# A change to a kernel

A Trainium2 kernel in Tile for eight cores. Each change is traced through the code before it is run; then its result is given, and at the end why.

## The inputs

From the reference program:

~~~python
kernel_name = 'mk_decoder_preln_d1_seqx_r4_095a4c'
~~~

The reference program's inputs, by name, type and shape, before any split over the cores:

~~~text
x: bfloat16 [4, 1024, 256]
ctx_1024: bfloat16 [4, 77, 256]
L0_attn_qkv_w: bfloat16 [768, 256]
L0_attn_qkv_b: bfloat16 [768]
L0_attn_out_w: bfloat16 [256, 256]
L0_attn_out_b: bfloat16 [256]
L0_xattn_Wq: bfloat16 [256, 256]
L0_xattn_bq: bfloat16 [256]
L0_xattn_Wk: bfloat16 [256, 256]
L0_xattn_bk: bfloat16 [256]
L0_xattn_Wv: bfloat16 [256, 256]
L0_xattn_bv: bfloat16 [256]
L0_xattn_Wo: bfloat16 [256, 256]
L0_xattn_bo: bfloat16 [256]
L0_ffn_W_router: bfloat16 [256, 8]
L0_ffn_b_router: bfloat16 [8]
L0_ffn_W1: bfloat16 [8, 256, 1024]
L0_ffn_b1: bfloat16 [8, 1024]
L0_ffn_W2: bfloat16 [8, 1024, 256]
L0_ffn_b2: bfloat16 [8, 256]
~~~

## The kernel

This version passes the check below.

~~~python
import ml_dtypes
import numpy as np
import concourse.bass as bass
from concourse import mybir
from concourse.kernels.custom_comms.mesh import tile_mesh_allgather_device
from contextlib import ExitStack
BF = mybir.dt.bfloat16
F32 = mybir.dt.float32
AF = mybir.ActivationFunctionType
OP = mybir.AluOpType
AX = mybir.AxisListType
D, H, DH = 256, 16, 16
S, SQ, CTX = 1024, 512, 77
NE, FF = 8, 1024
I32 = mybir.dt.int32
PSUM = bass.MemoryType.PSUM
CHUNKS = ((0, 256), (256, 256))
def input_shard_spec():
    return {
        "x": (("core_a", "core_b"), None, None),
        "ctx_1024": (("core_a", "core_b"), None, None),
    }
def _tables():
    il = np.arange(128)
    q = np.zeros((128, SQ))
    kown = np.zeros((128, SQ))
    koth = np.zeros((2, 128, SQ))
    for j in range(4):
        for qb in range(4):
            sl = slice(128 * qb, 128 * qb + 128)
            q[32 * j + 16 + qb, sl] = 1
            q[32 * j + 20 + qb, sl] = 1
            q[32 * j + 24 + qb, sl] = il
            for lb in range(4):
                kl = slice(128 * lb, 128 * lb + 128)
                for tab, dist in ((kown, lb - qb), (koth[0], lb + 4 - qb), (koth[1], lb - 4 - qb)):
                    s = np.sign(dist)
                    tab[32 * j + 16 + qb, kl] = -4 * 128 * abs(dist)
                    tab[32 * j + 20 + qb, kl] = -4 * s * il
                    tab[32 * j + 24 + qb, kl] = 4 * s
        kown[32 * j + 28 : 32 * j + 30] = 1
        koth[:, 32 * j + 28 : 32 * j + 30] = 1
    slope = np.zeros((128, 4))
    for t in range(4):
        for j in range(4):
            slope[32 * j + 16 : 32 * j + 28, t] = 0.5 ** (4 * t + j)
            slope[32 * j + 28 : 32 * j + 32, t] = 1
    dist = np.abs(il[:, None] - il[None, :]).astype(np.float32)
    selb = np.zeros((128, 128))
    for j in range(4):
        selb[32 * j + 16, 32 * j : 32 * j + 32] = 1
    return q, kown, koth, slope, dist, selb
def kernel(tc, ins, outs):
    nc = tc.nc
    ins = {k: v[:] for k, v in ins.items()}
    out = outs[0][:].rearrange("b s d -> (b s) d")
    bf = lambda a: np.ascontiguousarray(a).astype(ml_dtypes.bfloat16)
    tq, tko, tkx, tslope, tdist, tselb = _tables()
    c_id = nc.inline_tensor(bf(np.eye(128)), name="c_id")
    c_q = nc.inline_tensor(bf(tq), name="c_q")
    c_ko = nc.inline_tensor(bf(tko), name="c_ko")
    c_kx = nc.inline_tensor(bf(tkx), name="c_kx")
    c_sl = nc.inline_tensor(tslope.astype(np.float32), name="c_sl")
    c_selb = nc.inline_tensor(bf(tselb), name="c_selb")
    def nosync(a, b):
        tc.add_manual_dep(a.ins, b.ins.name, mybir.DependencyInfo(mybir.DependencyClass.NoSync, mybir.DependencyReason.DATA), reason="order")
    def sync(a, b):
        tc.add_manual_dep(a.ins, b.ins.name, mybir.DependencyInfo(mybir.DependencyClass.Sync, mybir.DependencyReason.DATA), reason="order")
    with ExitStack() as es:
        cst = es.enter_context(tc.tile_pool(name="cst", bufs=1))
        wk = es.enter_context(tc.tile_pool(name="wk", bufs=2))
        pp = es.enter_context(tc.tile_pool(name="pp", bufs=8))
        ps2 = es.enter_context(tc.tile_pool(name="ps2", bufs=3, space=PSUM))
        ps1 = es.enter_context(tc.tile_pool(name="ps1", bufs=1, space=PSUM))
        def C(shape, dt, name):
            return cst.tile(shape, dt, name=name)
        def big(shape, dt, name):
            return ps2.tile(shape, dt, name=name, tag="sp")
        def pt(shape, dt, name):
            return ps1.tile(shape, dt, name=name, tag="ps1")
        def order(insts):
            for a, b in zip(insts, insts[1:]):
                nosync(b, a)
        xt = C([128, 8, D], BF, "xt")
        wqkv = C([128, 6, D], BF, "wqkv")
        ident = C([128, 128], BF, "ident")
        qtab = C([128, SQ], BF, "qtab")
        ktab = C([128, 2, SQ], BF, "ktab")
        slope = C([128, 4], F32, "slope")
        x = ins["x"]
        half = nc.sync.snap(nc.sync.partition_id() % 2)
        order([
            nc.sync.dma_start(xt[:, 0:4, :], x[0, bass.ds(half * 512, 512), :].rearrange("(t p) d -> p t d", p=128)),
            nc.sync.dma_start(xt[:, 4:8, :], x[0, bass.ds((1 - half) * 512, 512), :].rearrange("(t p) d -> p t d", p=128)),
            nc.sync.dma_start(ktab[:, 1, :], c_kx[bass.ds(half, 1)].rearrange("o p s -> p (o s)")),
        ])
        order([
            nc.scalar.dma_start(ident[:], c_id[:]),
            nc.scalar.dma_start(wqkv[:], ins["L0_attn_qkv_w"].rearrange("(i p) d -> p i d", p=128)),
            nc.scalar.dma_start(qtab[:], c_q[:]),
            nc.scalar.dma_start(ktab[:, 0, :], c_ko[:]),
        ])
        rq = C([128, 128], BF, "rq")
        nc.vector.memset(rq[0:32, :], 0.0)
        qb = ins["L0_attn_qkv_b"].rearrange("(t j w e) -> t j w e", t=4, j=4, w=3)
        disti = C([128, 128], I32, "disti")
        dist = C([128, 128], F32, "dist")
        order([
            nc.gpsimd.iota(disti[:], [[1, 128]], base=0, channel_multiplier=-1),
            nc.gpsimd.dma_start(rq[0:4, :].rearrange("t (j e) -> t j e", j=4)[:, :, 0:16], qb[:, :, 0, :]),
            nc.gpsimd.dma_start(slope[:], c_sl[:]),
            nc.gpsimd.dma_start(rq[4:8, :].rearrange("t (j e) -> t j e", j=4)[:, :, 0:16], qb[:, :, 2, :]),
        ])
        di = nc.vector.scalar_tensor_tensor(dist[:], disti[:], -1.0, disti[:], OP.mult, OP.max)
        wqT = C([128, 2, H, 32], BF, "wqT")
        wkT = C([128, 2, H, 32], BF, "wkT")
        wvT = C([128, 2, H, DH], BF, "wvT")
        vaug = C([128, 8, H, 32], BF, "vaug")
        nc.gpsimd.memset(wqT[:, :, :, 16:32], 0.0)
        nc.gpsimd.memset(wkT[:, :, :, 16:32], 0.0)
        nc.gpsimd.memset(vaug[:, :, :, 16:32], 1.0)
        def rsqrt(mv, n, tag):
            v = wk.tile([128, n], F32, name=tag + "v", tag="rs_v")
            y = wk.tile([128, n], F32, name=tag + "y", tag="rs_y")
            a = wk.tile([128, n], F32, name=tag + "a", tag="rs_a")
            u = wk.tile([128, n], F32, name=tag + "u", tag="rs_u")
            nc.vector.tensor_scalar(v[:], mv[:, :, 1], 1e-5, None, OP.add)
            nc.vector.tensor_scalar(y[:].bitcast(I32), v[:].bitcast(I32), -0.5, 1597463007.0, OP.mult, OP.add)
            nc.vector.tensor_scalar(a[:], v[:], -0.5, None, OP.mult)
            for _ in range(2):
                nc.vector.tensor_tensor(u[:], y[:], y[:], OP.mult)
                nc.vector.tensor_tensor(u[:], u[:], a[:], OP.mult)
                nc.vector.scalar_tensor_tensor(y[:], u[:], 1.5, y[:], OP.add, OP.mult)
            return y
        def layernorm(src, n, name, ps, norm, evac, dstT):
            st = wk.tile([128, n, 6], F32, name=name + "_st", tag="ln_st")
            mv = wk.tile([128, n, 2], F32, name=name + "_mv", tag="ln_mv")
            for i in range(n):
                nc.vector.bn_stats(st[:, i, :], src(i))
            for i in range(n):
                nc.vector.bn_aggr(mv[:, i, :], st[:, i, :])
            rs = rsqrt(mv, n, name)
            if "s" in norm:
                nb = wk.tile([128, n], F32, name=name + "_nb", tag="ln_nb")
                nc.vector.scalar_tensor_tensor(nb[:], mv[:, :, 0], -1.0, rs[:], OP.mult, OP.mult)
            xn = wk.tile([128, n, D], BF, name=name + "_xn", tag="ln_xn")
            p = ps([128, 2, n * 128], BF, name + "_T")
            for i in range(n):
                if norm[i] == "v":
                    nc.vector.tensor_scalar(xn[:, i, :], src(i), mv[:, i, 0:1], rs[:, i : i + 1], OP.subtract, OP.mult)
                else:
                    nc.scalar.activation(xn[:, i, :], src(i), AF.Identity, bias=nb[:, i : i + 1], scale=rs[:, i : i + 1])
                for c in range(2):
                    nc.tensor.transpose(p[:, c, 128 * i : 128 * i + 128], xn[:, i, 128 * c : 128 * c + 128], ident[:])
            w = n * 128 // len(evac)
            for j, e in enumerate(evac):
                (nc.vector.tensor_copy if e == "v" else nc.scalar.copy)(dstT[:, :, w * j : w * j + w], p[:, :, w * j : w * j + w])
            return xn
        ex = C([128, H, 128], BF, "ex")
        def ex_heads(t):
            for h in range(4 * t, 4 * t + 4):
                nc.scalar.activation(ex[:, h, :], dist[:], AF.Exp, scale=-(0.5**h))
        ex_heads(0)
        for c in range(2):
            p = big([128, 6 * 128], BF, "wT")
            for i in range(6):
                nc.tensor.transpose(p[:, 128 * i : 128 * i + 128], wqkv[:, i, 128 * c : 128 * c + 128], ident[:])
            pv = p[:].rearrange("p (h w e) -> p h w e", h=H, w=3)
            nc.scalar.copy(wqT[:, c, :, 0:16], pv[:, :, 0, :])
            nc.scalar.copy(wkT[:, c, :, 0:16], pv[:, :, 1, :])
            nc.scalar.copy(wvT[:, c], pv[:, :, 2, :])
        qcol = C([128, 4], F32, "qcol")
        vcolb = C([128, 4], BF, "vcolb")
        p = pt([128, 32], BF, "rqT")
        nc.tensor.transpose(p[:], rq[0:32, :], ident[0:32, 0:32])
        nc.scalar.copy(qcol[:], p[:, 0:4])
        nc.scalar.copy(vcolb[:], p[:, 4:8])
        qT = C([128, 4, SQ], BF, "qT")
        kT = C([128, 4, 2, 512], BF, "kT")
        xnT = C([128, 2, S], BF, "xnT")
        def prep_q(t, lo=0, n=512, ps=None):
            p = (ps or pt)([128, n], F32, "qp")
            for c in range(2):
                nc.tensor.matmul(p[:], wqT[:, c, 4 * t : 4 * t + 4, :].rearrange("p h e -> p (h e)"), xnT[:, c, lo : lo + n], start=c == 0, stop=c == 1)
            nc.vector.scalar_tensor_tensor(qT[:, t, lo : lo + n], p[:], qcol[:, t : t + 1], qtab[:, lo : lo + n], OP.add, OP.add)
        def prep_k(t, hf, lo=0, n=512, ps=None):
            p = (ps or pt)([128, n], F32, "kp")
            for c in range(2):
                nc.tensor.matmul(p[:], wkT[:, c, 4 * t : 4 * t + 4, :].rearrange("p h e -> p (h e)"), xnT[:, c, 512 * hf + lo : 512 * hf + lo + n], start=c == 0, stop=c == 1)
            nc.vector.scalar_tensor_tensor(kT[:, t, hf, lo : lo + n], ktab[:, hf, lo : lo + n], slope[:, t : t + 1], p[:], OP.mult, OP.add)
        def prep_v(kb, ps=None, cp=None):
            p = (ps or pt)([128, 2, 256], F32, "vp")
            for i in range(2):
                for c in range(2):
                    nc.tensor.matmul(p[:, i, :], xnT[:, c, 128 * (kb + i) : 128 * (kb + i) + 128], wvT[:, c].rearrange("p h e -> p (h e)"), start=c == 0, stop=c == 1)
            (cp or nc.vector.tensor_copy)(vaug[:, kb : kb + 2, :, 0:16], p[:].rearrange("p i (h e) -> p i h e", h=H))
        layernorm(lambda i: xt[:, i, :], 4, "ln1a", big, "vvss", "vs", xnT[:, :, 0:512])
        prep_q(0, 0, 256, big)
        prep_k(0, 0, 0, 256, big)
        prep_k(0, 0, 256, 256, big)
        prep_v(0, big, nc.scalar.copy)
        prep_v(2, pt, nc.scalar.copy)
        layernorm(lambda i: xt[:, 4 + i, :], 4, "ln1b", pt, "ssss", "sv", xnT[:, :, 512:1024])
        warm = C([128, 512], BF, "warm")
        nc.vector.memset(warm[:], 1.0)
        wps = ps1.tile([128, 512], F32, name="wps", tag="acc")
        for _ in range(16):
            nc.tensor.matmul(wps[:], warm[:, 0:128], warm[:], start=True, stop=True)
        rows = C([128, 128], BF, "rows")
        nc.vector.memset(rows[:], 0.0)
        selb = C([128, 128], BF, "selb")
        outb1 = C([1, D], BF, "outb1")
        brb = C([128, NE], BF, "brb")
        bo1 = C([1, D], BF, "bo1")
        woutr = C([128, 2, D], BF, "woutr")
        xw = {n: C([128, 2, D], BF, "x" + n) for n in ("Wq", "Wk", "Wv", "Wo")}
        ctxr = C([CTX, D], BF, "ctxr")
        wrt = C([128, 2, NE], BF, "wrt")
        b2t = C([NE, D], BF, "b2t")
        ones1 = C([1, 128], BF, "ones1")
        nc.gpsimd.memset(ones1[:], 1.0)
        w1 = C([128, NE, 2, FF], BF, "w1")
        w2 = C([128, NE, 8, D], BF, "w2")
        def late_loads(after):
            ld = [
                (selb[:], c_selb[:]),
                (woutr[:], ins["L0_attn_out_w"].rearrange("(c p) d -> p c d", p=128)),
                (xw["Wo"][:], ins["L0_xattn_Wo"].rearrange("(c p) d -> p c d", p=128)),
                (ctxr[:], ins["ctx_1024"][0]),
                (xw["Wk"][:], ins["L0_xattn_Wk"].rearrange("(c p) d -> p c d", p=128)),
                (xw["Wq"][:], ins["L0_xattn_Wq"].rearrange("(c p) d -> p c d", p=128)),
                (xw["Wv"][:], ins["L0_xattn_Wv"].rearrange("(c p) d -> p c d", p=128)),
                (rows[0:64, :], ins["L0_ffn_b1"].rearrange("e (c f) -> (e c) f", f=128)),
            ]
            ld += [(rows[64 + 2 * i : 66 + 2 * i, :], ins["L0_xattn_" + n].rearrange("(c f) -> c f", f=128)) for i, n in enumerate(("bq", "bk", "bv"))]
            ld += [
                (outb1[:], ins["L0_attn_out_b"].partition_broadcast(1)),
                (bo1[:], ins["L0_xattn_bo"].partition_broadcast(1)),
                (brb[:], ins["L0_ffn_b_router"].partition_broadcast(128)),
                (wrt[:], ins["L0_ffn_W_router"].rearrange("(c p) e -> p c e", p=128)),
                (b2t[:], ins["L0_ffn_b2"]),
            ]
            for e in range(NE):
                ld.append((w1[:, e], ins["L0_ffn_W1"][e].rearrange("(c p) f -> p c f", p=128)))
                ld.append((w2[:, e], ins["L0_ffn_W2"][e].rearrange("(c p) d -> p c d", p=128)))
            prev = None
            for d, s in ld:
                a = nc.sync.dma_start(d, s)
                sync(a, after)
                if prev is not None:
                    nosync(a, prev)
                prev = a
        woT = C([128, 4, 2, 128], BF, "woT")
        xWoT = C([128, 2, D], BF, "xWoT")
        gT = C([128, 2, CTX], BF, "gT")
        kbr = C([1, CTX], BF, "kbr")
        vo = C([CTX, D], BF, "vo")
        outr = C([1, D], BF, "outr")
        cols = C([128, 72], F32, "cols")
        colsb = C([128, 72], BF, "colsb")
        b1c = lambda e, f: cols[:, e * 8 + f : e * 8 + f + 1]
        bqc = lambda c: colsb[:, 64 + c : 65 + c]
        bkc = lambda c: colsb[:, 66 + c : 67 + c]
        bvc = lambda c: colsb[:, 68 + c : 69 + c]
        def late_weights():
            wop = C([128, 2, 4, 4, 32], BF, "wop")
            nc.gpsimd.memset(wop[:], 0.0)
            for c in range(2):
                nc.gpsimd.tensor_copy(wop[:, c, :, :, 0:16], woutr[:, c, :].rearrange("p (t j e) -> p t j e", t=4, j=4))
            for t in range(4):
                p = pt([128, 256], BF, "wT2")
                for i in range(2):
                    nc.tensor.transpose(p[:, 128 * i : 128 * i + 128], wop[:, i, t].rearrange("p j e -> p (j e)"), ident[:])
                nc.vector.tensor_copy(woT[:, t].rearrange("p c o -> p (c o)"), p[:])
                yield
            p = pt([1, D], F32, "obp")
            for t in range(4):
                nc.tensor.matmul(p[:], vcolb[:, t : t + 1], woT[:, t].rearrange("p c o -> p (c o)"), start=t == 0, stop=t == 3)
            nc.vector.tensor_tensor(outr[:], p[:], outb1[:], OP.add)
            yield
            p = pt([128, 128], BF, "rowsT")
            nc.tensor.transpose(p[:], rows[:], ident[:])
            nc.vector.tensor_copy(cols[:], p[:, 0:72])
            nc.vector.tensor_copy(colsb[:], p[:, 0:72])
            yield
            p = pt([128, 2, 256], BF, "wT2")
            for c in range(2):
                for i in range(2):
                    nc.tensor.transpose(p[:, c, 128 * i : 128 * i + 128], xw["Wo"][:, i, 128 * c : 128 * c + 128], ident[:])
            nc.vector.tensor_copy(xWoT[:], p[:])
            yield
            ctxT = C([128, 2, CTX], BF, "ctxT")
            p = pt([128, 2, CTX + 1], BF, "ctxp")
            for c in range(2):
                nc.tensor.transpose(p[:, c, 0:CTX], ctxr[:, 128 * c : 128 * c + 128], ident[0:CTX, 0:CTX])
            nc.vector.tensor_copy(ctxT[:], p[:, :, 0:CTX])
            yield
            mT = C([128, 2, D], BF, "mT")
            nT = C([128, 2, D], BF, "nT")
            uvec = C([128, 2], BF, "uvec")
            wvec = C([128, 2], F32, "wvec")
            for lw, rw, dst in ((xw["Wk"], xw["Wq"], mT), (xw["Wv"], xWoT, nT)):
                p = pt([128, 2, D], F32, "mp")
                for a in range(2):
                    for c in range(2):
                        nc.tensor.matmul(p[:, a, :], lw[:, c, 128 * a : 128 * a + 128], rw[:, c, :], start=c == 0, stop=c == 1)
                nc.vector.tensor_copy(dst[:], p[:])
                yield
            p = pt([128, 4], F32, "up")
            for a in range(2):
                for c in range(2):
                    nc.tensor.matmul(p[:, a : a + 1], xw["Wk"][:, c, 128 * a : 128 * a + 128], bqc(c), start=c == 0, stop=c == 1)
            for a in range(2):
                for c in range(2):
                    nc.tensor.matmul(p[:, 2 + a : 3 + a], xw["Wq"][:, c, 128 * a : 128 * a + 128], bkc(c), start=c == 0, stop=c == 1)
            nc.vector.tensor_copy(uvec[:], p[:, 0:2])
            nc.vector.tensor_copy(wvec[:], p[:, 2:4])
            yield
            p = pt([128, 2, CTX], F32, "gp")
            for a in range(2):
                for c in range(2):
                    nc.tensor.matmul(p[:, a, :], mT[:, c, 128 * a : 128 * a + 128], ctxT[:, c, :], start=c == 0, stop=c == 1)
            for a in range(2):
                nc.vector.tensor_scalar(gT[:, a, :], p[:, a, :], wvec[:, a : a + 1], None, OP.add)
            yield
            p = pt([1, CTX], F32, "kbp")
            for c in range(2):
                nc.tensor.matmul(p[:], uvec[:, c : c + 1], ctxT[:, c, :], start=c == 0, stop=c == 1)
            nc.vector.tensor_copy(kbr[:], p[:])
            yield
            c2 = C([1, D], BF, "c2")
            p = pt([1, D], F32, "c2p")
            for c in range(2):
                nc.tensor.matmul(p[:], bvc(c), xWoT[:, c, :], start=c == 0, stop=c == 1)
            nc.vector.tensor_tensor(c2[:], p[:], bo1[:], OP.add)
            yield
            p = pt([CTX, D], F32, "vop")
            for c in range(2):
                nc.tensor.matmul(p[:], ctxT[:, c, :], nT[:, c, :], start=c == 0, stop=False)
            nc.tensor.matmul(p[:], ones1[:, 0:CTX], c2[:], start=False, stop=True)
            nc.vector.tensor_copy(vo[:], p[:])
            yield
        attT = C([128, 4, SQ], BF, "attT")
        chain = [None]
        def pe_block(insts):
            if chain[0] is not None:
                nosync(insts[0], chain[0])
            chain[0] = insts[-1]
        def attention(q0, Q, hooks):
            nk = 512 // Q
            nb = 8 // nk
            batches = [(t, b) for t in range(4) for b in range(nb)]
            live = {}
            accs = {}
            def scores(n):
                t, b = batches[n]
                sps = [big([128, 2, nk, Q], F32, "sp") for _ in range(2)]
                mm = []
                for kk in range(nk):
                    kb = b * nk + kk
                    for j in range(4):
                        r = 32 * j
                        mm.append(nc.tensor.matmul(sps[j // 2][:, j % 2, kk, :], kT[r : r + 32, t, kb // 4, 128 * (kb % 4) : 128 * (kb % 4) + 128], qT[r : r + 32, t, q0 : q0 + Q], start=True, stop=True, skip_group_check=True))
                pe_block(mm)
                live[n] = sps
            def exps(n):
                t, b = batches[n]
                out = []
                for pr, sp in enumerate(live[n]):
                    pe = pp.tile([128, 2, nk, Q], BF, name="pe")
                    a = nc.scalar.activation(pe[:], sp[:], AF.Exp, scale=0.25)
                    for kk in range(nk):
                        kb = b * nk + kk
                        o = 128 * kb - q0
                        if 0 <= o < Q:
                            h0 = 4 * t + 2 * pr
                            nc.gpsimd.tensor_tensor(pe[:, :, kk, o : o + 128], pe[:, :, kk, o : o + 128], ex[:, h0 : h0 + 2, :], OP.mult)
                    out.append(pe)
                live[n] = out
                return a
            def pv(n):
                t, b = batches[n]
                if b == 0:
                    accs[t] = ps1.tile([128, Q], F32, name="acc", tag="acc")
                acc = accs[t]
                pes = live.pop(n)
                mm = []
                for kk in range(nk):
                    kb = b * nk + kk
                    for j in range(4):
                        mm.append(nc.tensor.matmul(acc[32 * j : 32 * j + 32, :], vaug[:, kb, 4 * t + j, :], pes[j // 2][:, j % 2, kk, :], start=kb == 0, stop=kb == 7, skip_group_check=True))
                pe_block(mm)
                if b == nb - 1:
                    finish(t)
            def finish(t):
                acc = accs.pop(t)
                oraw = wk.tile([128, Q], BF, name="oraw")
                nc.vector.tensor_copy(oraw[:], acc[:])
                lb = pt([128, Q], F32, "lb")
                nc.tensor.matmul(lb[:], selb[:], oraw[:], start=True, stop=True)
                rl = wk.tile([128, Q], F32, name="rl")
                nc.vector.tensor_scalar(rl[:], lb[:], 1e-30, 0.0, OP.subtract, OP.max)
                nc.vector.reciprocal(rl[:], rl[:])
                nc.vector.tensor_tensor(attT[:, t, q0 : q0 + Q], oraw[:], rl[:], OP.mult)
            scores(0)
            for n in range(len(batches)):
                if n + 1 < len(batches):
                    scores(n + 1)
                a = exps(n)
                if n >= 1:
                    pv(n - 1)
                for f in hooks.get(n, ()):
                    f(a)
            pv(len(batches) - 1)
        res = C([128, 4, D], F32, "res")
        wm = C([128, 4, NE], F32, "wm")
        xn3T = C([128, 2, SQ], BF, "xn3T")
        def middle(q0, Q, ps):
            tts = range(q0 // 128, (q0 + Q) // 128)
            nt = len(tts)
            for tt in tts:
                p = ps([128, 256], F32, "op")
                for t in range(4):
                    nc.tensor.matmul(p[:], attT[:, t, 128 * tt : 128 * tt + 128], woT[:, t].rearrange("p c o -> p (c o)"), start=t == 0, stop=False)
                nc.tensor.matmul(p[:], ones1[:], outr[:], start=False, stop=True)
                nc.vector.tensor_tensor(res[:, tt, :], p[:], xt[:, tt, :], OP.add)
                yield
            xn2T = wk.tile([128, 2, Q], BF, name="xn2T")
            layernorm(lambda i: res[:, tts[i], :], nt, "ln2", ps, "vv", "v", xn2T[:])
            yield
            for i, tt in enumerate(tts):
                tsl = slice(128 * i, 128 * i + 128)
                p = ps([128, CTX], F32, "xs")
                for c in range(2):
                    nc.tensor.matmul(p[:], xn2T[:, c, tsl], gT[:, c, :], start=c == 0, stop=False)
                nc.tensor.matmul(p[:], ones1[:, 0:128], kbr[:], start=False, stop=True)
                nm = wk.tile([128, 1], F32, name="nm")
                nc.vector.tensor_reduce(nm[:], p[:], AX.X, OP.max)
                nc.vector.tensor_scalar(nm[:], nm[:], -1.0 / 16, None, OP.mult)
                px = wk.tile([128, CTX], BF, name="px")
                ls = wk.tile([128, 1], F32, name="ls")
                nc.scalar.activation(px[:], p[:], AF.Exp, bias=nm[:], scale=1.0 / 16, accum_out=ls[:])
                nc.vector.reciprocal(ls[:], ls[:])
                nc.vector.tensor_scalar(px[:], px[:], ls[:], None, OP.mult)
                p = ps([CTX, 128], BF, "pxT")
                nc.tensor.transpose(p[:], px[:], ident[:])
                pxT = wk.tile([CTX, 128], BF, name="pxTs")
                nc.vector.tensor_copy(pxT[:], p[:])
                p = ps([128, D], F32, "xo")
                for c in range(2):
                    nc.tensor.matmul(p[:], xn2T[:, c, tsl], xWoT[:, c, :], start=c == 0, stop=False)
                nc.tensor.matmul(p[:], pxT[:], vo[:], start=False, stop=True)
                nc.vector.tensor_tensor(res[:, tt, :], p[:], res[:, tt, :], OP.add)
                yield
            layernorm(lambda i: res[:, tts[i], :], nt, "ln3", ps, "vv", "v", xn3T[:, :, q0 : q0 + Q])
            yield
            wmb = wk.tile([128, nt, NE], BF, name="wmb")
            wmT = wk.tile([NE, nt, 128], BF, name="wmT")
            for i, tt in enumerate(tts):
                p = ps([128, NE], F32, "lg")
                for c in range(2):
                    nc.tensor.matmul(p[:], xn3T[:, c, 128 * tt : 128 * tt + 128], wrt[:, c, :], start=c == 0, stop=c == 1)
                lg = wk.tile([128, NE], F32, name="lgs")
                nc.vector.tensor_tensor(lg[:], p[:], brb[:], OP.add)
                m8 = wk.tile([128, 8], F32, name="m8")
                nc.vector.max(m8[:], lg[:])
                nm = wk.tile([128, 1], F32, name="nm2")
                nc.vector.tensor_scalar(nm[:], m8[:, 0:1], -1.0, None, OP.mult)
                ee = wk.tile([128, NE], F32, name="ee")
                nc.scalar.activation(ee[:], lg[:], AF.Exp, bias=nm[:])
                s2 = wk.tile([128, 1], F32, name="s2")
                nc.vector.scalar_tensor_tensor(wm[:, tt, :], lg[:], m8[:, 1:2], ee[:], OP.is_ge, OP.mult, accum_out=s2[:])
                nc.vector.reciprocal(s2[:], s2[:])
                nc.vector.tensor_scalar(wm[:, tt, :], wm[:, tt, :], s2[:], None, OP.mult)
                nc.vector.tensor_copy(wmb[:, i, :], wm[:, tt, :])
                p = ps([NE, 128], BF, "wmp")
                nc.tensor.transpose(p[:], wmb[:, i, :], ident[:])
                nc.vector.tensor_copy(wmT[:, i, :], p[:])
                p = ps([128, D], F32, "b2p")
                nc.tensor.matmul(p[:], wmT[:, i, :], b2t[:], start=True, stop=True)
                nc.vector.tensor_tensor(res[:, tt, :], p[:], res[:, tt, :], OP.add)
                yield
        def experts(q0, Q, ps):
            tts = range(q0 // 128, (q0 + Q) // 128)
            g = 512 // Q
            for e in range(NE):
                hT = wk.tile([128, 8, Q], BF, name="hT")
                for f0 in range(0, 8, 2):
                    p = ps([128, 2, Q], F32, "hp")
                    for i in range(2):
                        for c in range(2):
                            nc.tensor.matmul(p[:, i, :], w1[:, e, c, 128 * (f0 + i) : 128 * (f0 + i) + 128], xn3T[:, c, q0 : q0 + Q], start=c == 0, stop=c == 1)
                    for i in range(2):
                        f = f0 + i
                        if i and ps is not pt:
                            nc.scalar.activation(hT[:, f, :], p[:, i, :], AF.Relu, bias=b1c(e, f))
                        else:
                            nc.vector.tensor_scalar(hT[:, f, :], p[:, i, :], b1c(e, f), 0.0, OP.add, OP.max)
                    yield
                for i, tt in enumerate(tts):
                    p = ps([128, D], F32, "yp")
                    for f in range(8):
                        nc.tensor.matmul(p[:], hT[:, f, 128 * i : 128 * i + 128], w2[:, e, f, :], start=f == 0, stop=f == 7)
                    nc.vector.scalar_tensor_tensor(res[:, tt, :], p[:], wm[:, tt, e : e + 1], res[:, tt, :], OP.mult, OP.add)
                    yield
        def gather(q0, Q, k):
            nt = Q // 128
            mine = C([128, nt * D], BF, "mine%d" % k)
            every = C([128, 8, nt * D], BF, "every%d" % k)
            nc.vector.tensor_copy(mine[:], res[:, q0 // 128 : q0 // 128 + nt, :].rearrange("p t d -> p (t d)"))
            tile_mesh_allgather_device(tc, every[:], mine[:], "R p f -> S p R f", replica_groups=[list(range(8))])
            o = out.rearrange("(r t p) d -> p r t d", r=8, p=128)
            for r in range(8):
                eng = (nc.sync, nc.scalar)[r % 2]
                eng.dma_start(o[:, r, q0 // 128 : q0 // 128 + nt, :], every[:, r, :].rearrange("p (t d) -> p t d", t=nt))
        hooks = {
            0: [lambda a: late_loads(a), lambda a: prep_k(0, 1), lambda a: prep_v(4)],
            1: [lambda a: prep_v(6), lambda a: prep_q(0, 256, 256)],
            2: [lambda a: prep_q(1), lambda a: prep_k(1, 0), lambda a: ex_heads(1)],
            3: [lambda a: prep_k(1, 1)],
            5: [lambda a: prep_q(2), lambda a: prep_k(2, 0)],
            6: [lambda a: prep_k(2, 1), lambda a: ex_heads(2)],
            8: [lambda a: prep_q(3)],
            9: [lambda a: prep_k(3, 0)],
            10: [lambda a: prep_k(3, 1), lambda a: ex_heads(3)],
        }
        def pull(g, n):
            for _ in range(n):
                if next(g, "end") == "end":
                    return False
            return True
        lw = late_weights()
        for n in range(10, 16):
            hooks.setdefault(n, []).append(lambda a: pull(lw, 3))
        def chain_a():
            yield from middle(*CHUNKS[0], pt)
            yield from experts(*CHUNKS[0], pt)
        ga = chain_a()
        attention(*CHUNKS[0], hooks)
        pull(lw, 99)
        attention(*CHUNKS[1], {n: [lambda a: pull(ga, 2)] for n in range(1, 16)})
        gb = middle(*CHUNKS[1], big)
        more = True
        while pull(gb, 1):
            more = pull(ga, 3)
        pull(ga, 999)
        gather(*CHUNKS[0], 0)
        pull(experts(*CHUNKS[1], big), 999)
        gather(*CHUNKS[1], 1)
~~~

## The check

Each version is built for the chip and then run in the instruction-level simulator with its race detector on. The run must end, and the outputs must be finite and agree with the reference within bounds. A version can fail by a data race, a semaphore race, a deadlock, NaN or inf, wrong values, a read of memory that it has not written, or a refusal by the build. The simulator fills memory that was never written with NaN and refuses most reads of bytes that still belong to an earlier tile. Tile gives a tile its slot at its first write; tiles of one tag take their slots in the order in which the code first writes them, while other ready work may be reordered; a deadlock over slots is found when the kernel is built.

## Change 1, to the kernel above

~~~diff
--- before.py
+++ after.py
@@ -120,23 +120,16 @@
         nc.gpsimd.memset(wkT[:, :, :, 16:32], 0.0)
         nc.gpsimd.memset(vaug[:, :, :, 16:32], 1.0)
         def rsqrt(mv, n, tag):
-            v = wk.tile([128, n], F32, name=tag + "v", tag="rs_v")
             y = wk.tile([128, n], F32, name=tag + "y", tag="rs_y")
-            a = wk.tile([128, n], F32, name=tag + "a", tag="rs_a")
-            u = wk.tile([128, n], F32, name=tag + "u", tag="rs_u")
-            nc.vector.tensor_scalar(v[:], mv[:, :, 1], 1e-5, None, OP.add)
-            nc.vector.tensor_scalar(y[:].bitcast(I32), v[:].bitcast(I32), -0.5, 1597463007.0, OP.mult, OP.add)
-            nc.vector.tensor_scalar(a[:], v[:], -0.5, None, OP.mult)
-            for _ in range(2):
-                nc.vector.tensor_tensor(u[:], y[:], y[:], OP.mult)
-                nc.vector.tensor_tensor(u[:], u[:], a[:], OP.mult)
-                nc.vector.scalar_tensor_tensor(y[:], u[:], 1.5, y[:], OP.add, OP.mult)
+            nc.gpsimd.tensor_scalar(y[:], mv[:, :, 1], 1e-5, -0.5, OP.add, OP.pow)
             return y
-        def layernorm(src, n, name, ps, norm, evac, dstT):
+        def layernorm(src, n, name, ps, norm, evac, dstT, after=None, first=None):
             st = wk.tile([128, n, 6], F32, name=name + "_st", tag="ln_st")
             mv = wk.tile([128, n, 2], F32, name=name + "_mv", tag="ln_mv")
             for i in range(n):
-                nc.vector.bn_stats(st[:, i, :], src(i))
+                a = nc.vector.bn_stats(st[:, i, :], src(i))
+                if after is not None:
+                    nosync(a, after)
             for i in range(n):
                 nc.vector.bn_aggr(mv[:, i, :], st[:, i, :])
             rs = rsqrt(mv, n, name)
@@ -144,18 +137,21 @@
                 nb = wk.tile([128, n], F32, name=name + "_nb", tag="ln_nb")
                 nc.vector.scalar_tensor_tensor(nb[:], mv[:, :, 0], -1.0, rs[:], OP.mult, OP.mult)
             xn = wk.tile([128, n, D], BF, name=name + "_xn", tag="ln_xn")
-            p = ps([128, 2, n * 128], BF, name + "_T")
-            for i in range(n):
-                if norm[i] == "v":
-                    nc.vector.tensor_scalar(xn[:, i, :], src(i), mv[:, i, 0:1], rs[:, i : i + 1], OP.subtract, OP.mult)
-                else:
-                    nc.scalar.activation(xn[:, i, :], src(i), AF.Identity, bias=nb[:, i : i + 1], scale=rs[:, i : i + 1])
-                for c in range(2):
-                    nc.tensor.transpose(p[:, c, 128 * i : 128 * i + 128], xn[:, i, 128 * c : 128 * c + 128], ident[:])
-            w = n * 128 // len(evac)
+            last = None
             for j, e in enumerate(evac):
-                (nc.vector.tensor_copy if e == "v" else nc.scalar.copy)(dstT[:, :, w * j : w * j + w], p[:, :, w * j : w * j + w])
-            return xn
+                p = ps([128, 2, 256], BF, name + "_T")
+                for k in range(2):
+                    i = 2 * j + k
+                    if norm[i] == "v":
+                        last = nc.vector.tensor_scalar(xn[:, i, :], src(i), mv[:, i, 0:1], rs[:, i : i + 1], OP.subtract, OP.mult)
+                    else:
+                        nc.scalar.activation(xn[:, i, :], src(i), AF.Identity, bias=nb[:, i : i + 1], scale=rs[:, i : i + 1])
+                    for c in range(2):
+                        t = nc.tensor.transpose(p[:, c, 128 * k : 128 * k + 128], xn[:, i, 128 * c : 128 * c + 128], ident[:])
+                        if first is not None:
+                            nosync(t, first)
+                (nc.vector.tensor_copy if e == "v" else nc.scalar.copy)(dstT[:, :, 256 * j : 256 * j + 256], p[:])
+            return xn, last
         ex = C([128, H, 128], BF, "ex")
         def ex_heads(t):
             for h in range(4 * t, 4 * t + 4):
@@ -172,7 +168,7 @@
         qcol = C([128, 4], F32, "qcol")
         vcolb = C([128, 4], BF, "vcolb")
         p = pt([128, 32], BF, "rqT")
-        nc.tensor.transpose(p[:], rq[0:32, :], ident[0:32, 0:32])
+        rqt = nc.tensor.transpose(p[:], rq[0:32, :], ident[0:32, 0:32])
         nc.scalar.copy(qcol[:], p[:, 0:4])
         nc.scalar.copy(vcolb[:], p[:, 4:8])
         qT = C([128, 4, SQ], BF, "qT")
@@ -194,18 +190,22 @@
                 for c in range(2):
                     nc.tensor.matmul(p[:, i, :], xnT[:, c, 128 * (kb + i) : 128 * (kb + i) + 128], wvT[:, c].rearrange("p h e -> p (h e)"), start=c == 0, stop=c == 1)
             (cp or nc.vector.tensor_copy)(vaug[:, kb : kb + 2, :, 0:16], p[:].rearrange("p i (h e) -> p i h e", h=H))
-        layernorm(lambda i: xt[:, i, :], 4, "ln1a", big, "vvss", "vs", xnT[:, :, 0:512])
-        prep_q(0, 0, 256, big)
+        _, ln_a = layernorm(lambda i: xt[:, i, :], 4, "ln1a", big, "vvsv", "vs", xnT[:, :, 0:512], after=di, first=rqt)
+        prep_q(0, 0, 256, pt)
         prep_k(0, 0, 0, 256, big)
         prep_k(0, 0, 256, 256, big)
-        prep_v(0, big, nc.scalar.copy)
-        prep_v(2, pt, nc.scalar.copy)
-        layernorm(lambda i: xt[:, 4 + i, :], 4, "ln1b", pt, "ssss", "sv", xnT[:, :, 512:1024])
+        def warm_up(n, after):
+            for k in range(n):
+                m = nc.tensor.matmul(wps[:], warm[:, 0:128], warm[:], start=True, stop=True)
+                if k == 0 and after is not None:
+                    sync(m, after)
         warm = C([128, 512], BF, "warm")
         nc.vector.memset(warm[:], 1.0)
         wps = ps1.tile([128, 512], F32, name="wps", tag="acc")
-        for _ in range(16):
-            nc.tensor.matmul(wps[:], warm[:, 0:128], warm[:], start=True, stop=True)
+        warm_up(14, None)
+        warm_up(2, ln_a)
+        def ln_other():
+            layernorm(lambda i: xt[:, 4 + i, :], 4, "ln1b", pt, "svsv", "sv", xnT[:, :, 512:1024], after=ln_a)
         rows = C([128, 128], BF, "rows")
         nc.vector.memset(rows[:], 0.0)
         selb = C([128, 128], BF, "selb")
@@ -400,7 +400,7 @@
                 nc.tensor.matmul(lb[:], selb[:], oraw[:], start=True, stop=True)
                 rl = wk.tile([128, Q], F32, name="rl")
                 nc.vector.tensor_scalar(rl[:], lb[:], 1e-30, 0.0, OP.subtract, OP.max)
-                nc.vector.reciprocal(rl[:], rl[:])
+                nc.gpsimd.tensor_scalar(rl[:], rl[:], -1.0, None, OP.pow)
                 nc.vector.tensor_tensor(attT[:, t, q0 : q0 + Q], oraw[:], rl[:], OP.mult)
             scores(0)
             for n in range(len(batches)):
@@ -514,8 +514,8 @@
                 eng = (nc.sync, nc.scalar)[r % 2]
                 eng.dma_start(o[:, r, q0 // 128 : q0 // 128 + nt, :], every[:, r, :].rearrange("p (t d) -> p t d", t=nt))
         hooks = {
-            0: [lambda a: late_loads(a), lambda a: prep_k(0, 1), lambda a: prep_v(4)],
-            1: [lambda a: prep_v(6), lambda a: prep_q(0, 256, 256)],
+            0: [lambda a: late_loads(a), lambda a: prep_v(0), lambda a: prep_v(2), lambda a: ln_other(), lambda a: prep_k(0, 1)],
+            1: [lambda a: prep_v(4), lambda a: prep_v(6), lambda a: prep_q(0, 256, 256)],
             2: [lambda a: prep_q(1), lambda a: prep_k(1, 0), lambda a: ex_heads(1)],
             3: [lambda a: prep_k(1, 1)],
             5: [lambda a: prep_q(2), lambda a: prep_k(2, 0)],
~~~

### Trace

1. Inventory, hunk by hunk.
 - `rsqrt`: tags rs_v, rs_a and rs_u go. One `nc.gpsimd.tensor_scalar` with add then pow writes rs_y from `mv[:, :, 1]`.
 - `layernorm` statistics: an optional NoSync edge from each bn_stats to `after`.
 - `layernorm` body: one `[128, 2, 256]` BF PSUM tile per evac letter instead of one per call, an optional edge from the transposes to `first`, and a returned pair.
 - `rqt` names the rq transpose.
 - Preamble: ln1a norm becomes "vvsv", the first `prep_q` moves to `pt`, `prep_v(0)`, `prep_v(2)` and ln1b leave, and `warm_up` runs 14 + 2 matmuls on `wps` (tag acc).
 - `finish`: the reciprocal of `rl` becomes a GpSimd pow with -1.0.
 - Hooks 0 and 1: they take `prep_v(0)`, `prep_v(2)`, `ln_other` and `prep_v(4)`.

2. rsqrt operands. `mv` is `[128, n, 2]` F32, so `mv[:, :, 1]` is `[128, n]` with a step of two elements, and `y` is `[128, n]`. Both are in the SBUF pool wk, and the scalars are immediates. The Trainium skill's PSUM page bars GpSimd from PSUM, and neither operand is there. Value: (var + 1e-5) ** -0.5. The base is at least about 1e-5, so no NaN or inf arises, and the result is nearer the truth than two Newton steps. The Trainium skill does not say which ALU operations GpSimd accepts, so the legality of pow stays a small open risk.

3. Who reads `y`? On DVE, `rs[:, i : i + 1]` is a pointer scalar and `nb` is computed from it; on ACT it is `scale`. They are ordinary tile accesses, so a semaphore is generated from GpSimd to DVE and ACT. bn_aggr on DVE to GpSimd is likewise a tracked read after write. rs_y has two slots, with uses in the order ln1a, ln1b, ln2, ln3. ln2's first write needs ln1a's readers finished, and none of those depends on ln2.

4. layernorm loops. With n=4 and evac of two letters: j=0 takes k=0,1 so i=0,1; j=1 takes i=2,3. The destination is `256*j : 256*j+256`, that is 0:256 and 256:512 of a 512-wide dstT. With n=2 and evac "v": j=0, i=0,1, destination 0:256 of xn2T `[128,2,256]` or of a 256-wide slice of xn3T. All n tiles are covered. Shapes match: p is `[128, 2, 256]`, dstT's slice the same. `norm[3]` exists in "vvsv" and "svsv"; ln2 and ln3 index only 0 and 1. `nb` is made where "s" occurs, and in both four-tile calls it does. The other callers ignore the return value, so the pair breaks nothing.

5. PSUM space. The sp tag's largest tile is scores, 2*2*256*4 = 4096 bytes, two banks, times three slots = 6. The ps1 tag's largest is 2048 bytes = 1 bank, and acc is 2048 bytes = 1. That totals 8 banks. The new `_T` tile is 1024 bytes, and `qp` at `[128,256]` F32 is 1024 bytes in ps1. The sum is unchanged.

6. Can ps1's single slot jam? Its first writes run: rqT, qp, vp(0), vp(2), ln1b_T j=0, ln1b_T j=1, kp(0,1), vp(4), vp(6), qp. Tile j=1 needs the evacuation of j=0, which `nc.scalar.copy` does from p alone. vp(0) needs only xnT 0:512, filled by ln1a through sp tiles. kp(0,1) needs xnT 512:1024, from the two tiles before it. No entry waits for a later one.

7. The sp tag: wT, wT, ln1a_T, ln1a_T, kp, kp, then scores. Each preamble tile is evacuated by an instruction written before the next. scores(1)'s second tile is the fourth score tile of three slots and needs exps(0)'s first activation. That reads only scores(0)'s first tile, and scores(0) needs qT 0:256 and kT half 0, all traced earlier. It closes.

8. New edges. In `order`, `nosync(b, a)` puts b behind a, so `nosync(a, after)` puts bn_stats behind `di`. `di` needs only the GpSimd iota, with no path back from the layernorm. Transposes go behind `rqt`, which needs rq's memset and DMAs, ident and the ps1 slot, which is free at that point. `ln_a` is the i=3 tensor_scalar on DVE, so it is not None. `sync(m, ln_a)` holds the fifteenth warm matmul until ln1a is normalised; nothing in ln1a waits for that matmul. ln1b's bn_stats go behind `ln_a`, earlier on the same engine. There is no cycle.

9. acc tag: wps is first written by `warm_up(14, None)`, after `warm` and `wps` are bound, so the closure finds both names. The first `acc` tile of pv(0) waits for wps's last matmul, which depends on ln_a and on the memset of `warm`. The warm tile is memset before it is read.

10. Does each vaug and kT block exist before its first read? Q=256 gives nk=2, nb=4. scores(0) and scores(1) read kb 0-3, kT half 0 columns 0:512, from the two remaining `prep_k` calls. At n=0: scores(1), exps(0), then hooks: late loads, vaug 0,1; vaug 2,3; ln1b; kT half 1. At n=1: scores(2) reads kb 4,5, kT half 1, written in hook 0. pv(0) then reads vaug 0,1, already traced. Hook 1 writes vaug 4-7. At n=2: scores(3) and pv(1), vaug 2,3. At n=3: pv(2) reads 4,5; at n=4: pv(3) reads 6,7. In a later batch, scores(4) at n=3 needs t=1 q and both k halves; it reads kb 0,1, half 0, from hook 2. `prep_k(1, 1)` in hook 3 precedes scores(6) at n=5.

11. The moved ln1b must precede `prep_k(0, 1)` and `prep_v(4)`: the list in hook 0 puts `ln_other()` immediately before `prep_k(0, 1)`, and `prep_v(4)` now stands in hook 1. `prep_v(0)` and `prep_v(2)` precede ln_other but read xnT columns 0:512 only. `prep_q(0, 256, 256)` reads 256:512 from ln1a. No unwritten xnT is read.

12. PE chain: pe_block ties scores(2) before pv(0). scores(2) waits for kp(0,1) and therefore ln1b, whose transposes are outside the chain and traced earlier. ln1b needs ACT and GpSimd work that does not touch pv. Good.

13. finish. `rl` is SBUF F32 `[128, 256]`; DVE fills it from PSUM, GpSimd raises it in place, DVE multiplies. selb row 32j+16 selects the ones column of vaug for all 32 partitions of head j, so every partition holds a sum of exponentials, which is positive. Direction: data ** -1.0 is the reciprocal. Each Q7 core stays within its own partitions, and tracked waits tie it to DVE on both sides. `lb` is not touched by GpSimd. selb arrives through late_loads, first in hook 0, before finish(0) at n=4.

14. PSUM accumulation in vp: i=0 finishes both c passes before i=1 starts in the same bank, so clearing the bits does not lose a sum. The transposes in `_T` accumulate nothing.

15. Weighing: no fault is found in order, slots, coverage or values. The riskiest new access is scores(2) and the vaug reads after the moved preparation, closed by the hook 0 list ending in `ln_other()`, `prep_k(0, 1)`. What remains is the builder's acceptance of pow on GpSimd, which the printed lines do not settle. The forecast is a pass.

Verdict before the run: it passes the check (chance of passing: 87 in 100).

### Result

The version was refused by the build.

~~~text
AssertionError: tensor_scalar on nc.gpsimd: op0=add and op1=pow must each be one of bypass, add, subtract, mult, max, min, is_equal, is_gt, is_ge, is_le, is_lt, the Pool engine's TENSOR_SCALAR op set (neuron-cc: NCC_IXCG966 "Instruction engine check failed (Pool)"; a bit-vector op pair is a Vector-engine-only form there, NCC_IBIR766). not_equal and the bit-vector ops run on nc.vector.tensor_scalar; divide, pow, mod and abs_max on neither engine's tensor_scalar
~~~

## Trying a fix

The message refuses a `tensor_scalar` on `nc.gpsimd` with op0=add and op1=pow. That pair stands in `rsqrt`, in the line `nc.gpsimd.tensor_scalar(y[:], mv[:, :, 1], 1e-5, -0.5, OP.add, OP.pow)` that the change put in; add is in the listed set, pow is not. Steps 2 and 15 left this open and forecast a pass. `finish` has the same slip: `rl` is raised to -1.0 with `OP.pow` as op0. The message allows pow on neither engine's `tensor_scalar`, so moving the calls to `nc.vector` cures nothing. A repair has to supply both values by accepted operations. The Vector engine forms of the passing kernel do: the bit estimate with two Newton steps, and `nc.vector.reciprocal`. The reordered preamble, the split `_T` tiles and the moved hooks stay.

~~~diff
--- before.py
+++ after.py
@@ -121,6 +121,15 @@
         nc.gpsimd.memset(vaug[:, :, :, 16:32], 1.0)
         def rsqrt(mv, n, tag):
+            v = wk.tile([128, n], F32, name=tag + "v", tag="rs_v")
             y = wk.tile([128, n], F32, name=tag + "y", tag="rs_y")
-            nc.gpsimd.tensor_scalar(y[:], mv[:, :, 1], 1e-5, -0.5, OP.add, OP.pow)
+            a = wk.tile([128, n], F32, name=tag + "a", tag="rs_a")
+            u = wk.tile([128, n], F32, name=tag + "u", tag="rs_u")
+            nc.vector.tensor_scalar(v[:], mv[:, :, 1], 1e-5, None, OP.add)
+            nc.vector.tensor_scalar(y[:].bitcast(I32), v[:].bitcast(I32), -0.5, 1597463007.0, OP.mult, OP.add)
+            nc.vector.tensor_scalar(a[:], v[:], -0.5, None, OP.mult)
+            for _ in range(2):
+                nc.vector.tensor_tensor(u[:], y[:], y[:], OP.mult)
+                nc.vector.tensor_tensor(u[:], u[:], a[:], OP.mult)
+                nc.vector.scalar_tensor_tensor(y[:], u[:], 1.5, y[:], OP.add, OP.mult)
             return y
         def layernorm(src, n, name, ps, norm, evac, dstT, after=None, first=None):
@@ -401,5 +410,5 @@
                 rl = wk.tile([128, Q], F32, name="rl")
                 nc.vector.tensor_scalar(rl[:], lb[:], 1e-30, 0.0, OP.subtract, OP.max)
-                nc.gpsimd.tensor_scalar(rl[:], rl[:], -1.0, None, OP.pow)
+                nc.vector.reciprocal(rl[:], rl[:])
                 nc.vector.tensor_tensor(attT[:, t, q0 : q0 + Q], oraw[:], rl[:], OP.mult)
             scores(0)
~~~

No `OP.pow` is left, and every restored line was accepted in the passing kernel with the same operands. The tags rs_v, rs_a and rs_u return to the space they had there, and their writers and readers are all on the Vector engine. The remaining risk is a fault that the refusal hid, in the new edges, the ps1 order or the moved hooks; steps 4 to 12 hold on a recount, so a pass is likely. Chance of passing: 90 in 100.

The patched version passed the check.

The run confirms that, with both pow calls gone, nothing else in the change fails the check; the patched version was not run on a chip. The patch cures the fault and adds no order. It gives up the GpSimd share of `rsqrt` and `finish`. No run tested the `finish` hunk alone. The forecast's "steps 4 to 12 hold on a recount" is false of one clause in step 10: `scores(4)` reads only k half 0.

## Why change 1 failed

The rule comes from the build's message: both operations of a `tensor_scalar` on GpSimd must belong to the Pool engine's set. It judges the form of the instruction, so the memory, the shape and the sign of the base do not count. Before the change `rsqrt` used mult and add on the Vector engine and `finish` used `nc.vector.reciprocal`, so neither place needed pow.

On a chip. The build refuses this version, so no program exists and nothing reaches a chip.

The trace in hindsight. Step 2 went wrong in its weighing. It checked the memory, shape and value of the new GpSimd instruction, called the legality of pow "a small open risk" and moved on. Step 13 treated the second GpSimd pow as a question of memory, shape, value and synchronisation only. Step 15 named the open point again and still forecast a pass.

The printed code gave a warning: no line of the passing kernel uses `OP.pow`, and its GpSimd compute is `iota`, `memset`, `tensor_copy` and a `tensor_tensor` with `OP.mult`. `nc.gpsimd.tensor_scalar` was therefore a new form with a new operation, at two sites. That called for a lower chance than 87. The patched version passed with the new edges, the split `_T` tiles and the moved hooks in place, so the open point alone decided the case.

Step 10 slips where it says that `scores(4)` needs both k halves: it reads kb 0 and 1, in half 0 only, as the same sentence then says. This does not change its conclusion.

To carry over. When a change puts arithmetic on GpSimd in an instruction form, or with an operation, that the kernel has not used there, check each op against the Pool engine's set for that form before tracing slots and order; pow is refused in `tensor_scalar` on both GpSimd and the Vector engine.
